# A change to a kernel

A Trainium2 kernel in Tile. Each change is traced through the code before it is run; then its result is given, and at the end why.

## The inputs

From the reference program:

~~~python
kernel_name = 'mk_gps_d2_gnn_r16_b4cb25'
~~~

The reference program's inputs, by name, type and shape:

~~~text
x: float32 [6250, 256]
src: int32 [106250]
dst: int32 [106250]
L0_gnn_W: float32 [256, 8, 32]
L0_gnn_att_src: float32 [8, 32]
L0_gnn_att_dst: float32 [8, 32]
L0_gnn_bias: float32 [256]
L0_mix_Wqkv: float32 [768, 256]
L0_mix_ln1_g: float32 [256]
L0_mix_ln1_b: float32 [256]
L0_mix_W1: float32 [256, 256]
L0_mix_b1: float32 [256]
L0_mix_W2: float32 [256, 256]
L0_mix_b2: float32 [256]
L0_mix_ln2_g: float32 [256]
L0_mix_ln2_b: float32 [256]
L0_ffn_router_w: float32 [8, 256]
L0_ffn_w1: float32 [8, 256, 256]
L0_ffn_b1: float32 [8, 256]
L0_ffn_w2: float32 [8, 256, 256]
L0_ffn_b2: float32 [8, 256]
L1_gnn_W1: float32 [4, 64, 256]
L1_gnn_a1: float32 [4, 128]
L1_gnn_W2: float32 [256, 256]
L1_gnn_a2: float32 [512]
L1_mix_W_qkv: float32 [256, 768]
L1_mix_b_qkv: float32 [768]
L1_mix_W_out: float32 [256, 256]
L1_mix_b_out: float32 [256]
L1_ffn_W1: float32 [256, 1024]
L1_ffn_b1: float32 [1024]
L1_ffn_Wg: float32 [1024, 8]
L1_ffn_bg: float32 [8]
L1_ffn_Wd: float32 [8, 1024, 256]
L1_ffn_bd: float32 [8, 256]
~~~

## The kernel

This version passes the check below. Parts that the changes do not touch are left out, as marked.

~~~python
import math
from contextlib import ExitStack
import concourse.bass as bass
import concourse.tile as tile
from concourse import mybir
from concourse._compat import with_exitstack
from concourse.masks import make_identity
F32 = mybir.dt.float32
F32R = mybir.dt.float32r
BF = mybir.dt.bfloat16
I32 = mybir.dt.int32
AF = mybir.ActivationFunctionType
ALU = mybir.AluOpType
AX = mybir.AxisListType
PSUM = bass.MemoryType.PSUM
DRAM = bass.MemoryType.DRAM
P = 128
N = 6250
D = 256
E = 106250
NB = 49
NP = NB * P
BL = N - (NB - 1) * P
NT = 18
NPC = 3
NH = NT // NPC
CAP = NT * P
TW = 264
MT = 7 * P
EC = 831
CH = [3] * 15 + [2] * 2
SC = [20, 16, 13]
SCM = max(SC)
CM = max(CH)
CW = CM * P
FM = 2
FW = FM * P
NEG = -1e30
PAD_DST = 1 << 20
AHEAD = 2
def ap_of(ap, offset, dims):
    return bass.AP(tensor=ap.tensor, offset=ap.offset + offset, ap=[list(d) for d in dims])
class Filler:
    def __init__(self):
        self.q = []
        self.first = []
        self.free = True
    def add(self, gen):
        self.q.append(gen)
    def add_first(self, gen):
        self.first.append(gen)
    def run(self, budget):
        while budget > 0 and (self.q or self.first):
            if self.first and self.free:
                for cost in self.first.pop(0):
                    budget -= abs(cost)
                continue
            try:
                cost = next(self.q[0])
                self.free = cost < 0
                budget -= abs(cost)
            except StopIteration:
                self.q.pop(0)
                self.free = True
    def drain(self):
        self.run(1e30)
@with_exitstack
def gps_kernel(ctx, tc, I, out, dbg=None):
    nc = tc.nc
    V, S_, G, TE, SP = nc.vector, nc.scalar, nc.gpsimd, nc.tensor, nc.sync
    dram = ctx.enter_context(tc.tile_pool(name="dram", bufs=1, space=DRAM))
    const = ctx.enter_context(tc.tile_pool(name="const", bufs=1))
    ps = ctx.enter_context(tc.tile_pool(name="ps", bufs=1, space=PSUM))
    def bank(tag):
        return ps.tile([P, 512], F32, tag=tag, bufs={"agg": 2, "sm": 2, "mm": 4}[tag], name=tag)
    ident = const.tile([P, P], F32, name="ident")
    make_identity(nc, ident)
    iota_row = const.tile([P, P], F32, name="iota_row")
    iota_col = const.tile([P, 1], F32, name="iota_col")
    ones = const.tile([P, P], F32, name="ones")
    V.memset(ones[:], 1.0)
    eps5 = const.tile([P, 1], F32, name="eps5")
    V.memset(eps5[:], 1e-5)
    tie = const.tile([P, 8], F32, name="tie")
    srcx = const.tile([P, NB, NT], I32, name="srcx")
    nov = const.tile([P, 1], I32, name="nov")
    keep = const.tile([P, NB], F32, name="keep")
    rel = const.tile([P, NB, NT], BF, name="rel")
    iota_bf = const.tile([P, P], BF, name="iota_bf")
    rfm = const.tile([P, NB, NT], BF, name="rfm")
    rbm = const.tile([P, NB, NT], BF, name="rbm")
    fm = const.tile([P, NB, NT], BF, name="fm")
    lm = const.tile([P, NB, NT], BF, name="lm")
    adp0 = const.tile([P, NB, 24], BF, name="adp0")
    adp1 = const.tile([P, NB, 12], BF, name="adp1")
    adp2 = const.tile([P, NB, 3], BF, name="adp2")
    mv0 = const.tile([P, NB, 2], F32, name="mv0")
    rs0 = const.tile([P, NB], F32, name="rs0")
    nm0 = const.tile([P, NB], F32, name="nm0")
    relT = dram.tile([NB, NT, P], BF, name="relT")
    rmask = dram.tile([2, NB, P], F32, name="rmask")
    dcopy = dram.tile([P, EC], I32, name="dcopy")
    table0 = dram.tile([2 * NP, TW], F32, name="table0")
    table1 = dram.tile([2 * NP, TW], F32, name="table1")
    meta = dram.tile([MT, 4], I32, name="meta")
    xmid = dram.tile([NP, D], F32, name="xmid")
    xmix = dram.tile([NP, D], F32, name="xmix")
    xn3 = [dram.tile([n * P, D], F32, name=f"xn3_{i}") for i, n in enumerate(SC)]
    xres = dram.tile([NP, D], F32, name="xres")
    ybuf = [dram.tile([(n + 7) * P, D], F32, name=f"ybuf_{i}") for i, n in enumerate(SC)]
    sp = ctx.enter_context(tc.tile_pool(name="sp", bufs=2))
    chunks = []
    for n in CH:
        chunks.append((sum(CH[:len(chunks)]), n))
    NC = len(CH)
# ... lines 116 to 123 left out
    def split(hi, lo, src):
        S_.activation(hi, src, AF.Copy)
        V.tensor_sub(lo, src, hi.bitcast(F32))
    def mm3(o, ah, al, bh, bl, start, stop):
        TE.matmul(o, ah, bh, start=start, stop=False)
        TE.matmul(o, ah, bl, start=False, stop=False)
        TE.matmul(o, al, bh, start=False, stop=stop)
    def stats(mv, x, n):
        st = sp.tile([P, CM, 6], F32, tag="bnst", bufs=2, name="bnst")
        for j in range(n):
            V.bn_stats(out=st[:, j, :], in_=x[:, j, :])
            V.bn_aggr(out=mv[:, j, :], in_=st[:, j, :])
    def rstd_of(r, nm, mv):
        S_.activation(r, mv[:, :, 1], AF.Sqrt, bias=eps5[:])
        V.reciprocal(r, r)
        V.scalar_tensor_tensor(nm, mv[:, :, 0], -1.0, r, op0=ALU.mult, op1=ALU.mult)
    def normed(o, x, r, nm, n):
        for j in range(n):
            S_.activation(o[:, j, :], x[:, j, :], AF.Identity, bias=nm[:, j:j + 1], scale=r[:, j:j + 1])
    def layernorm(o, x, n):
        mv = sp.tile([P, CM, 2], F32, tag="mv", bufs=2, name="mv")
        r = sp.tile([P, 2, CM], F32, tag="rstd", bufs=3, name="rstd")
        stats(mv, x, n)
        rstd_of(r[:, 0, :n], r[:, 1, :n], mv[:, :n])
        normed(o, x, r[:, 0], r[:, 1], n)
    def bcast_row(pool, name, src, width, q=None):
        t = pool.tile([P, width], F32, tag=name, name=name)
        (q or SP).dma_start(t[:], ap_of(src, 0, [[0, P], [1, width]]))
        return t
    def col_vec(pool, name, src, k):
        t = pool.tile([P, k], F32, tag=name, name=name)
        SP.dma_start(t[:], src.rearrange("(k p) -> p k", p=P))
        return t
    def kd(ap):
        return ap.rearrange("(k p) n -> p k n", p=P)
    def load_kd(pool, name, src, n, tag=None):
        t = pool.tile([P, 2, n], F32, tag=tag or name, name=name)
        SP.dma_start(t[:], kd(src))
        return t
    def split_w(pool, name, t, n):
        hi = pool.tile([P, 2, n], F32R, tag=name + "h", bufs=1, name=name + "h")
        lo = pool.tile([P, 2, n], F32R, tag=name + "l", bufs=1, name=name + "l")
        split(hi[:], lo[:], t)
        return hi, lo
    def fold(pool, dst, w, att, H):
        for k in range(2):
            pr = pool.tile([P, D], F32, tag="fold", name="fold")
            V.tensor_tensor(out=pr[:], in0=w[:, k, :D], in1=att[:], op=ALU.mult)
            V.tensor_reduce(out=dst[:, k, :], in_=pr[:].rearrange("p (h d) -> p h d", h=H), axis=AX.X, op=ALU.add)
    def transp(pool, name, xt, n, bufs=1, w=None):
        w = w or (CW if n > 1 else P)
        hi = pool.tile([P, 2, w], F32R, tag=name + "h", bufs=bufs, name=name + "h")
        lo = pool.tile([P, 2, w], F32R, tag=name + "l", bufs=bufs, name=name + "l")
        for k in range(2):
            pt_ = bank("mm")
            for j in range(n):
                TE.transpose(pt_[:, j * P:(j + 1) * P], xt[:, j, k * P:(k + 1) * P], ident[:])
            split(hi[:, k, :n * P], lo[:, k, :n * P], pt_[:, :n * P])
        return hi, lo
    def rows_of(ap, b0, n):
        return ap[b0 * P:(b0 + n) * P, :].rearrange("(j p) f -> p j f", p=P)
    def load_nodes(t, src, b0, n):
        if b0 + n == NB and src is I["x"]:
            V.memset(t[:, n - 1, :], 0.0)
            SP.dma_start(t[:BL, n - 1, :], src[(NB - 1) * P:N, :])
            n -= 1
        if n:
            SP.dma_start(t[:, :n], rows_of(src, b0, n))
    def bc(v, n):
        return v[:, None, :].to_broadcast([P, n, D])
    def top(c, pl, n, ntop):
        sh = [P, n, 8]
        def t_(tag, w=8):
            return sp.tile([P, CM, w], F32, tag=tag, bufs=2, name=tag)[:, :n, :]
# ... lines 198 to 231 left out
    def edge_ranges(pp):
        ir = pp.tile([P, P], I32, name="ir")
# ... lines 234 to 236 left out
        ic = pp.tile([P, 1], I32, name="ic")
# ... lines 238 to 240 left out
        d0 = pp.tile([P, 1], I32, name="d0")
        SP.dma_start(d0[:], ap_of(dst_p, 1, [[EC, P], [1, 1]]))
        SP.dma_start(dcopy[:], ap_of(dst_p, 1, [[EC, P], [1, EC]]))
        d0f = pp.tile([P, 1], F32, name="d0f")
        V.tensor_copy(d0f[:], d0[:])
        thr = pp.tile([P, P], F32, name="thr")
        V.tensor_scalar(thr[:], iota_row[:], float(P), None, op0=ALU.mult)
        lt = pp.tile([P, P], F32, name="lt")
        V.tensor_scalar(lt[:], thr[:], d0f[:, 0:1], None, op0=ALU.is_gt)
        pq = bank("sm")
        TE.matmul(pq[:P, 0:1], lt[:], ones[:, 0:1], start=True, stop=True)
        q = pp.tile([P, 1], F32, name="q")
        V.tensor_scalar(q[:], pq[:, 0:1], -1.0, 0.0, op0=ALU.add, op1=ALU.max)
        qi = pp.tile([P, 1], I32, name="qi")
        V.tensor_copy(qi[:], q[:])
        drow = pp.tile([P, EC], I32, name="drow")
        G.indirect_dma_start(out=drow[:], out_offset=None, in_=dcopy[:],
                             in_offset=bass.IndirectOffsetOnAxis(ap=qi[:, 0:1], axis=0))
        drf = pp.tile([P, EC], BF, name="drf")
        thc = pp.tile([P, 1], F32, name="thc")
        V.tensor_scalar(thc[:], iota_col[:], float(P), None, op0=ALU.mult)
        cnt = pp.tile([P, 1], F32, name="cnt")
        V.tensor_scalar(drf[:], drow[:], thc[:, 0:1], None, op0=ALU.is_lt)
        V.tensor_reduce(out=cnt[:], in_=drf[:], axis=AX.X, op=ALU.add)
        ptr = pp.tile([P, 1], F32, name="ptr")
        V.scalar_tensor_tensor(ptr[:], q[:], float(EC), cnt[:], op0=ALU.mult, op1=ALU.add)
        pt_ = bank("sm")
        TE.transpose(pt_[:1, :P], ptr[:, 0:1], ident[:])
        ptri = pp.tile([1, P], I32, name="ptri")
        V.tensor_copy(ptri[:], pt_[:1, :P])
        ptrf = pp.tile([1, P], F32, name="ptrf")
        V.tensor_copy(ptrf[:], pt_[:1, :P])
        pb = bank("sm")
        TE.matmul(pb[:, :P], ones[0:1, :], ptrf[:], start=True, stop=True)
        c = pp.tile([P, NB + 1], F32, name="c")
        V.tensor_copy(c[:], pb[:, :NB + 1])
        n_ = pp.tile([P, NB], F32, name="n_")
        V.tensor_sub(n_[:], c[:, 1:], c[:, :NB])
        V.tensor_scalar(keep[:], n_[:], float(CAP), None, op0=ALU.is_le)
        ni = pp.tile([P, NB], I32, name="ni")
# ... lines 281 to 283 left out
        k_ = pp.tile([P, NB], F32, name="k_")
        V.tensor_mul(k_[:], n_[:], keep[:])
        V.tensor_sub(n_[:], n_[:], k_[:])
        end = pp.tile([P, NB], F32, name="end")
# ... lines 288 to 290 left out
        mi = pp.tile([P, 7, 4], I32, name="mi")
        mt = pp.tile([P, 4], F32, name="mt")
        for k in range(7):
# ... lines 294 to 298 left out
            eq = pp.tile([P, 2, NB], F32, tag="eq", bufs=2, name="eq")
            for j, v in enumerate((n_[:], c[:, :NB])):
                V.scalar_tensor_tensor(eq[:, j, :], iota_row[:, :NB], mt[:, 2:3], v, op0=ALU.is_equal, op1=ALU.mult)
            se = pp.tile([P, 2], F32, tag="se", bufs=2, name="se")
# ... lines 303 to 308 left out
        zero = pp.tile([P, TW], F32, name="zero")
        V.memset(zero[:], 0.0)
        for t in (table0, table1):
            S_.dma_start(t[NP:].rearrange("(p j) w -> p j w", p=P), zero[:, None, :].to_broadcast([P, NB, TW]))
        return ptri
    def edge_loads(pp, ptri):
        dsth = pp.tile([P, NB, NT + 2], I32, name="dsth")
        srcr = pp.tile([P, NB, NT], I32, name="srcr")
        for b in range(NB):
            r = SP.value_load(ptri[0:1, b:b + 1], min_val=0, max_val=E)
            SP.dma_start(srcr[:, b, :], src_p[bass.ds(r, CAP)].rearrange("(p t) -> p t", t=NT))
            w = dst_p[bass.ds(r, CAP)]
            SP.dma_start(dsth[:, b, :], bass.AP(tensor=w.tensor, offset=w.offset, ap=[[NT, P], [1, NT + 2]]))
        return srcr, dsth
    GB = 7
    def edge_flags(pp, srcr, dsth, g):
        bs = slice(g * GB, (g + 1) * GB)
        kp = keep[:, bs, None]
        ov = pp.tile([P, GB], F32, tag="ov", bufs=2, name="ov")
        V.tensor_scalar(ov[:], keep[:, bs], -1.0, 1.0, op0=ALU.mult, op1=ALU.add)
        node = pp.tile([P, GB], F32, tag="node", bufs=2, name="node")
        V.tensor_scalar(node[:], iota_row[:, bs], float(P), iota_col[:, 0:1], op0=ALU.mult, op1=ALU.add)
        on = pp.tile([P, GB], F32, tag="on", bufs=2, name="on")
        V.tensor_mul(on[:], node[:], ov[:])
        V.tensor_tensor(out=srcx[:, bs, :], in0=srcr[:, bs, :], in1=kp.to_broadcast([P, GB, NT]), op=ALU.mult)
        x_ = pp.tile([P, GB], F32, tag="x_", bufs=2, name="x_")
        V.scalar_tensor_tensor(x_[:], ov[:], float(NP), on[:], op0=ALU.mult, op1=ALU.add)
        V.tensor_tensor(out=srcx[:, bs, 0], in0=srcx[:, bs, 0], in1=x_[:], op=ALU.add)
        df = pp.tile([P, GB, NT + 2], F32, tag="df", bufs=1, name="df")
# ... lines 338 to 344 left out
        base = pp.tile([P, GB], F32, tag="base", bufs=2, name="base")
        V.tensor_scalar(base[:], iota_row[:, bs], float(P), None, op0=ALU.mult)
        rf_ = pp.tile([P, GB, NT], F32, tag="rf_", bufs=1, name="rf_")
        V.tensor_sub(rf_[:], cur, base[:, :, None].to_broadcast([P, GB, NT]))
        V.tensor_copy(rel[:, bs, :], rf_[:])
        def flag(o, a, b2):
            V.tensor_tensor(out=o, in0=a, in1=b2, op=ALU.not_equal)
            V.tensor_scalar(o, o, NEG, None, op0=ALU.mult)
# ... lines 353 to 355 left out
        flag(rbm[:, bs, 0:NT - 1], cur[:, :, 0:NT - 1], cur[:, :, 1:NT])
        flag(fm[:, bs, :], cur, df[:, :, 0:1].to_broadcast([P, GB, NT]))
        flag(lm[:, bs, :], cur, df[:, :, NT + 1:NT + 2].to_broadcast([P, GB, NT]))
        rm = pp.tile([P, 2, GB], F32, tag="rm", bufs=2, name="rm")
        V.tensor_copy(rm[:, 0, :], fm[:, bs, NT - 1])
        V.tensor_copy(rm[:, 1, :], lm[:, bs, 0])
        pr = bank("sm")
        TE.transpose(pr[:2 * GB, :P], rm[:].rearrange("p a b -> p (a b)"), ident[:])
        rmT = pp.tile([2 * GB, P], F32, tag="rmT", bufs=2, name="rmT")
        S_.activation(rmT[:], pr[:2 * GB, :P], AF.Copy)
        for a in range(2):
            SP.dma_start(rmask[a, bs, :], rmT[a * GB:(a + 1) * GB, :])
        pr = bank("sm")
        TE.transpose(pr[:GB * NT, :P], rf_[:].rearrange("p a b -> p (a b)"), ident[:])
        rT = pp.tile([GB * NT, P], BF, tag="rT", bufs=2, name="rT")
        S_.activation(rT[:], pr[:GB * NT, :P], AF.Copy)
        SP.dma_start(relT[bs].rearrange("b t p -> (b t) p"), rT[:])
    vbuf = [const.tile([8, 2, P + 1], F32, name=f"vbuf{i}") for i in range(2)]
    for v in vbuf:
        V.memset(v[:, 0, 0:1], NEG)
        V.memset(v[:, 1, P:P + 1], NEG)
    nblk = [0]
    gp = None
    RB = 8
    def gat_gather(table, b):
        halves = []
        for h in range(NPC):
            rows = gp.tile([P, NH, TW], F32, tag="rows", bufs=RB, name="rows")
            for t in range(NH):
                G.indirect_dma_start(
                    out=rows[:, t, :], out_offset=None, in_=table[:],
                    in_offset=bass.IndirectOffsetOnAxis(ap=srcx[:, b, h * NH + t:h * NH + t + 1], axis=0))
            halves.append(rows)
        return halves
    def gat_pre(adp, b, H):
        stb = gp.tile([P, NT, P], BF, tag="stb", bufs=2, name="stb")
        SP.dma_start(stb[:], ap_of(relT[:], b * CAP, [[0, P], [P, NT], [1, P]]))
        V.tensor_scalar(stb[:], stb[:], iota_col[:, 0:1], None, op0=ALU.is_equal)
        rmt = gp.tile([8, 2, P], F32, tag="rmt", bufs=2, name="rmt")
        SP.dma_start(rmt[:H], ap_of(rmask[:], b * P, [[0, H], [NB * P, 2], [1, P]]))
        pad = bank("sm")
        for t in range(NT):
            TE.matmul(pad[:, t * 3 * H:(t + 1) * 3 * H], stb[:, t, :], adp[:, b, :3 * H], start=True, stop=True)
        ad = gp.tile([P, H, NT], F32, tag="adt", bufs=2, name="adt")
        V.tensor_reduce(out=ad, in_=pad[:, :NT * 3 * H].rearrange("p (t k h) -> p h t k", t=NT, k=3),
                        axis=AX.X, op=ALU.add)
        return ad, rmt
    def gat_scores(b, H, slope, rows, pre):
        ad, rmt = pre
        sh = [P, H, NT]
        e = gp.tile([P, H, NT], F32, tag="e", bufs=2, name="e")
        for h in range(NPC):
            hs = slice(h * NH, (h + 1) * NH)
            V.tensor_tensor(out=e[:, :, hs], in0=rows[h][:, :, D:D + H].rearrange("p t h -> p h t"),
                            in1=ad[:, :, hs], op=ALU.add)
        V.scalar_tensor_tensor(e, e, slope, e, op0=ALU.mult, op1=ALU.max)
        e2 = e[:].rearrange("p h t -> p (h t)")
        if H > 1:
            rf = gp.tile([P, H, NT], F32, tag="rf", bufs=2, name="rf")
            rb = gp.tile([P, H, NT], F32, tag="rb", bufs=2, name="rb")
            S_.activation(rf, rfm[:, b:b + 1, :].to_broadcast(sh), AF.Copy)
            S_.activation(rb, rbm[:, b:b + 1, :].to_broadcast(sh), AF.Copy)
            rf2 = rf.rearrange("p h t -> p (h t)")
            rb2 = rb.rearrange("p h t -> p (h t)")
        else:
            rf2, rb2 = rfm[:, b, :], rbm[:, b, :]
        f = gp.tile([P, H, NT], F32, tag="f", bufs=2, name="f")
        bk = gp.tile([P, H, NT], F32, tag="bk", bufs=2, name="bk")
        f2 = f.rearrange("p h t -> p (h t)")
        b2 = bk.rearrange("p h t -> p (h t)")
        V.tensor_tensor_scan(f2, rf2, e2, NEG, op0=ALU.add, op1=ALU.max)
        V.tensor_tensor_scan(b2[:, ::-1], rb2[:, ::-1], e2[:, ::-1], NEG, op0=ALU.add, op1=ALU.max)
        pc = bank("sm")
        TE.transpose(pc[:H, 0:P], f[:, :, NT - 1], ident[:])
        TE.transpose(pc[:H, P:2 * P], bk[:, :, 0], ident[:])
        vb = vbuf[nblk[0] % 2]
        nblk[0] += 1
        V.tensor_tensor_scan(vb[:H, 0, 1:P + 1], rmt[:H, 0, :], pc[:H, 0:P], NEG, op0=ALU.add, op1=ALU.max)
        V.tensor_tensor_scan(vb[:H, 1, 0:P][:, ::-1], rmt[:H, 1, ::-1], pc[:H, P:2 * P][:, ::-1], NEG,
                             op0=ALU.add, op1=ALU.max)
        TE.transpose(pc[:, 2 * P:2 * P + H], vb[:H, 0, 0:P], ident[:H, :H])
        TE.transpose(pc[:, 2 * P + H:2 * P + 2 * H], vb[:H, 1, 1:P + 1], ident[:H, :H])
        pb = pc[:, 2 * P:2 * P + 2 * H]
        V.tensor_tensor(out=f, in0=f, in1=bk, op=ALU.max)
        V.tensor_tensor(out=bk, in0=fm[:, b:b + 1, :].to_broadcast(sh),
                        in1=pb[:, 0:H, None].to_broadcast(sh), op=ALU.add)
        V.tensor_tensor(out=f, in0=f, in1=bk, op=ALU.max)
        V.tensor_tensor(out=bk, in0=lm[:, b:b + 1, :].to_broadcast(sh),
                        in1=pb[:, H:2 * H, None].to_broadcast(sh), op=ALU.add)
        V.tensor_tensor(out=f, in0=f, in1=bk, op=ALU.max)
        V.tensor_sub(e, e, f)
        return e
    def gat_block(b, H, slope, rows, pre):
        e = gat_scores(b, H, slope, rows, pre)
        pa = bank("agg")
        w = D + H if H > 1 else 258
        if H == 1:
            pe = gp.tile([P, NT], F32, tag="pe", bufs=2, name="pe")
            S_.activation(pe[:], e.rearrange("p h t -> p (h t)"), AF.Exp)
        for h in range(NPC):
            hs = slice(h * NH, (h + 1) * NH)
            s = gp.tile([P, NH, P], F32, tag="s", bufs=3, name="s")
            V.tensor_tensor(out=s[:], in0=iota_bf[:, None, :].to_broadcast([P, NH, P]),
                            in1=rel[:, b, hs, None].to_broadcast([P, NH, P]), op=ALU.is_equal)
            r = rows[h]
            if H > 1:
                S_.activation(r[:, :, D:D + H].rearrange("p t h -> p h t"), e[:, :, hs], AF.Exp)
                r4 = r[:, :, :D].rearrange("p t (h d) -> p t h d", h=H)
                V.tensor_tensor(out=r4, in0=r4,
                                in1=r[:, :, D:D + H, None].to_broadcast([P, NH, H, D // H]), op=ALU.mult)
            else:
                for t in range(NH):
                    S_.activation(s[:, t, :], s[:, t, :], AF.Copy, scale=pe[:, h * NH + t:h * NH + t + 1])
            for t in range(NH):
                TE.matmul(pa[:, :w], s[:, t, :], r[:, t, :w], start=(h == 0 and t == 0),
                          stop=(h == NPC - 1 and t == NH - 1))
        return pa
    def put_ad(adp, b, pst, c0, H):
        t = sp.tile([P, 8], F32, tag="adr", bufs=2, name="adr")[:, :H]
        V.tensor_copy(adp[:, b, 0:H], pst[:, c0:c0 + H])
        V.tensor_sub(t, pst[:, c0:c0 + H], adp[:, b, 0:H])
        V.tensor_copy(adp[:, b, H:2 * H], t)
        V.tensor_sub(t, t, adp[:, b, H:2 * H])
        V.tensor_copy(adp[:, b, 2 * H:3 * H], t)
    def overfull(table, adp, H, slope, den):
        with tc.tile_pool(name="ov", bufs=1) as op:
            def t_(tag, w, dt=F32):
                return op.tile([P, w], dt, tag=tag, name=tag)
# ... lines 484 to 487 left out
            with tc.For_i(0, n, 1) as i:
# ... lines 489 to 502 left out
                V.tensor_tensor(out=rl[:], in0=di[:], in1=mi[:, 1:2], op=ALU.subtract)
                s, sT, sb, sm = t_("os", P), t_("osT", P), t_("osb", P, BF), t_("osm", P)
                V.tensor_scalar(s[:], iota_row[:], rl[:, 0:1], None, op0=ALU.is_equal)
                pt_ = bank("sm")
                TE.transpose(pt_[:, :P], s[:], ident[:])
                V.tensor_copy(sT[:], pt_[:, :P])
                V.tensor_copy(sb[:], pt_[:, :P])
                V.tensor_scalar(sm[:], pt_[:, :P], -1.0, -NEG, op0=ALU.add, op1=ALU.mult)
                pad = bank("sm")
                TE.matmul(pad[:, :3 * H], sb[:], adp[:].rearrange("p b k -> p (b k)")[:, bass.ds(rb * (3 * H), 3 * H)],
                          start=True, stop=True)
                e, tm = t_("oe", H), t_("otm", H)
                V.tensor_reduce(out=e[:], in_=pad[:, :3 * H].rearrange("p (k h) -> p h k", k=3), axis=AX.X, op=ALU.add)
                V.tensor_add(e[:], e[:], row[:, D:D + H])
                V.scalar_tensor_tensor(e[:], e[:], slope, e[:], op0=ALU.mult, op1=ALU.max)
                for h in range(H):
                    dg, em = t_("odg", P), t_("oem", P)
                    V.tensor_scalar(dg[:], ident[:], e[:, h:h + 1], None, op0=ALU.mult)
                    pe = bank("mm")
                    TE.matmul(pe[:, :P], ones[:], dg[:], start=True, stop=True)
                    V.tensor_add(em[:], pe[:, :P], sm[:])
                    V.tensor_reduce(out=tm[:, h:h + 1], in_=em[:], axis=AX.X, op=ALU.max)
                mo, cb = t_("omo", H), t_("ocb", 1)
# ... lines 526 to 529 left out
                S_.activation(mo[:], mo[:], AF.Exp)
                pm = bank("sm")
                TE.matmul(pm[:, :H], sT[:], mx[:], start=True, stop=True)
                V.tensor_sub(e[:], e[:], pm[:, :H])
# ... lines 534 to 536 left out
                def heads(v):
                    return v[:, :D].rearrange("p (h d) -> p h d", h=H)
                def bc_(v):
                    return v.rearrange("p (h o) -> p h o", o=1).to_broadcast([P, H, D // H])
                V.tensor_tensor(out=heads(msg), in0=heads(row), in1=bc_(msg[:, D:]), op=ALU.mult)
                pa = bank("agg")
                TE.matmul(pa[:, :D + H], s[:], msg[:], start=True, stop=True)
                V.tensor_tensor(out=heads(acc), in0=heads(acc), in1=bc_(mo[:]), op=ALU.mult)
# ... lines 545 to 553 left out
    def den0(o, a):
        V.tensor_scalar(o, a, 1e-16, None, op0=ALU.add)
    def den1(o, a):
        V.tensor_scalar(o, a, 1e-30, None, op0=ALU.max)
    def attention(table, adp, H, slope, done, filler, budget):
        rows = {b: gat_gather(table, b) for b in range(AHEAD)}
        pre = {0: gat_pre(adp, 0, H)}
        for b in range(NB):
            if b + AHEAD < NB:
                rows[b + AHEAD] = gat_gather(table, b + AHEAD)
            if b + 1 < NB:
                pre[b + 1] = gat_pre(adp, b + 1, H)
            done(b, gat_block(b, H, slope, rows.pop(b), pre.pop(b)))
            filler.run(budget(b))
    fl = Filler()
    pro_cm = tc.tile_pool(name="pro", bufs=1)
    pro = pro_cm.__enter__()
    pp_cm = tc.tile_pool(name="prep", bufs=1)
    pp = pp_cm.__enter__()
    xs = pro.tile([P, NB, D], F32, bufs=1, name="xs")
# ... lines 574 to 576 left out
    wt = pro.tile([P, 2, 272], F32, tag="wld", bufs=1, name="wt")
# ... lines 578 to 581 left out
    kvh = pro.tile([P, 2, 512], F32R, name="kvh")
    kvl = pro.tile([P, 2, 512], F32R, name="kvl")
    for i in range(2):
        cs = slice(i * D, (i + 1) * D)
        wt = pro.tile([P, 2, 272], F32, tag="wld", bufs=1, name="wkv")
# ... lines 587 to 593 left out
    ves = [pro.tile([P, 2, 130], F32, tag=f"ve{i}", bufs=1, name=f"ve{i}") for i in range(2)]
    for v in ves:
        V.memset(v[:, :, P:P + 1], 1.0)
    pkv = [bank("agg") for _ in range(2)]
    for ci in range(NC):
        b0, n = chunks[ci]
        normed(xs[:, b0:b0 + n], xs[:, b0:b0 + n], rs0[:, b0:b0 + n], nm0[:, b0:b0 + n], n)
        xh, xl = transp(pro, "pxt", xs[:, b0:b0 + n], n, 2)
        for j in range(n):
            b = b0 + j
            js = slice(j * P, (j + 1) * P)
            kr = BL if b == NB - 1 else P
            ph = bank("mm")
            for k in range(2):
                mm3(ph[:, :272], xh[:, k, js], xl[:, k, js], w0h[:, k, :], w0l[:, k, :], k == 0, k == 1)
            ht = pro.tile([P, 264], F32, tag="ht", bufs=2, name="ht")
            S_.activation(ht[:], ph[:, :264], AF.Copy)
            put_ad(adp0, b, ph, 264, 8)
            SP.dma_start(table0[b * P:(b + 1) * P, :], ht[:])
            pk = bank("mm")
            for k in range(2):
                mm3(pk[:, :512], xh[:, k, js], xl[:, k, js], kvh[:, k, :], kvl[:, k, :], k == 0, k == 1)
            ex = pro.tile([P, D], F32, tag="ex", bufs=2, name="ex")
            S_.activation(ex[:], pk[:, :D], AF.Exp)
            ke = pro.tile([P, D], F32, tag="ke", bufs=2, name="ke")
# ... lines 619 to 627 left out
    kvbd = const.tile([P, 2, 132], F32, name="kvbd")
# ... lines 629 to 637 left out
    with tc.tile_pool(name="w0", bufs=1, reuse_waits="tile") as wp, \
            tc.tile_pool(name="g0", bufs=1, reuse_waits="tile") as gp:
        tw_cm = tc.tile_pool(name="tw0", bufs=2, reuse_waits="tile")
# ... lines 641 to 648 left out
        g2 = bcast_row(wp, "g2", I["L0_mix_ln2_g"], D)
# ... lines 650 to 652 left out
        w1h = wp.tile([P, 8, 2, D], F32R, name="w1h")
        w1l = wp.tile([P, 8, 2, D], F32R, name="w1l")
        w2e = wp.tile([P, 8, 2, D], F32, name="w2e")
# ... lines 656 to 659 left out
        b1e = wp.tile([P, 8, 2], F32, name="b1e")
        SP.dma_start(b1e[:], I["L0_ffn_b1"].rearrange("e (k p) -> p e k", p=P))
        b2e = wp.tile([8, D], F32, name="b2e")
        SP.dma_start(b2e[:], I["L0_ffn_b2"])
        wt = tw.tile([P, 2, 272], F32, tag="wld1", bufs=1, name="wt1")
# ... lines 665 to 669 left out
        dp_cm = tc.tile_pool(name="d0", bufs=1, reuse_waits="tile")
        dp = dp_cm.__enter__()
        accs = {}
        def mix0(ci):
            b0, n = chunks[ci]
            nt = n * P
            x = dp.tile([P, CM, D], F32, tag="cx", bufs=3, name="cx")
            accs[ci] = x
            load_nodes(x, I["x"], b0, n)
            xn = dp.tile([P, CM, D], F32, tag="cxn", name="cxn")
# ... lines 680 to 682 left out
            qt = dp.tile([P, 2, CW], F32, tag="qt", name="qt")
            for m in range(2):
                pq_ = bank("mm")
                for k in range(2):
                    mm3(pq_[:, :nt], qh[:, k, m * P:(m + 1) * P], ql[:, k, m * P:(m + 1) * P],
                        xh[:, k, :nt], xl[:, k, :nt], k == 0, k == 1)
                ex = dp.tile([P, CW], F32, tag="he", bufs=2, name="exq")
# ... lines 690 to 693 left out
            u = dp.tile([P, CM, D], F32, tag="u", name="u")
            for j in range(n):
                pt_ = bank("mm")
                for c in range(2):
                    TE.matmul(pt_[:, c * 132:(c + 1) * 132], qt[:, c, j * P:(j + 1) * P], kvbd[:, c, :],
                              start=True, stop=True)
                pv = pt_[:, :264].rearrange("p (c n) -> p c n", c=2)
                z = sp.tile([P, 2, 4], F32, tag="z", bufs=2, name="z")
                V.tensor_scalar(z[:], pv[:, :, P:P + 4], 1e-6, None, op0=ALU.add)
# ... lines 703 to 713 left out
            hm = dp.tile([P, 2, CW], F32, tag="qt", name="hm")
            for m in range(2):
                ph_ = bank("mm")
                for k in range(2):
                    mm3(ph_[:, :nt], m1h[:, k, m * P:(m + 1) * P], m1l[:, k, m * P:(m + 1) * P],
# ... lines 719 to 722 left out
            for j in range(n):
                py = bank("mm")
                for k in range(2):
                    TE.matmul(py[:, :D], hm[:, k, j * P:(j + 1) * P], m2[:, k, :], start=(k == 0), stop=(k == 1))
# ... lines 727 to 733 left out
        def gat0_done(b, pa):
# ... lines 735 to 737 left out
            rd = sp.tile([P, 8], F32, tag="rd", bufs=2, name="rd")
            V.tensor_scalar(rd[:], pa[:, D:D + 8], 1e-16, None, op0=ALU.add)
            V.reciprocal(rd[:], rd[:])
            t = dp.tile([P, D], F32, tag="gt", bufs=2, name="gt")
# ... lines 742 to 750 left out
        def moe(ci):
# ... lines 752 to 754 left out
            xn = dp.tile([P, CM, D], F32, tag="cxn", name="cxn2")
# ... lines 756 to 758 left out
            yield .25 * n
            pl = bank("sm")
            for j in range(n):
                i = 0
# ... lines 763 to 767 left out
            cmb = sp.tile([P, CM, 8], F32, tag="cmb", bufs=2, name="cmb")
            top(cmb[:, :n], pl[:, :n * 8].rearrange("p (j e) -> p j e", e=8), n, 2)
            yield .9 * n
            pcT = bank("sm")
            for j in range(n):
                TE.transpose(pcT[:8, j * P:(j + 1) * P], cmb[:, j, :], ident[:])
            cT = sp.tile([8, CW], F32, tag="cT", bufs=1, name="cT")
            S_.activation(cT[:, :nt], pcT[:8, :nt], AF.Copy)
            for j in range(n):
                pb_ = bank("mm")
                TE.matmul(pb_[:, :D], cT[:, j * P:(j + 1) * P], b2e[:], start=True, stop=True)
                V.tensor_add(acc[:, j, :], acc[:, j, :], pb_[:, :D])
                yield .5
            for e in range(8):
                h = dp.tile([P, 2, CW], F32, tag="he", bufs=2, name="he")
                for m in range(2):
                    ph_ = bank("mm")
                    for k in range(2):
                        ms = slice(m * P, (m + 1) * P)
# ... lines 787 to 790 left out
                for j in range(n):
                    py = bank("mm")
                    for k in range(2):
                        TE.matmul(py[:, :D], h[:, k, j * P:(j + 1) * P], w2e[:, e, k, :],
# ... lines 795 to 802 left out
            xn = dp.tile([P, CM, D], F32, tag="cxn", name="cxn3")
# ... lines 804 to 806 left out
            for j in range(n):
                ph = bank("mm")
                for k in range(2):
                    js = slice(j * P, (j + 1) * P)
                    mm3(ph[:, :264], xh[:, k, js], xl[:, k, js], z1h[:, k, :], z1l[:, k, :], k == 0, k == 1)
                ht = dp.tile([P, TW], F32, tag="ht", bufs=2, name="ht1")
# ... lines 813 to 823 left out
    with tc.tile_pool(name="w1", bufs=1, reuse_waits="tile") as wp, \
            tc.tile_pool(name="g1", bufs=1, reuse_waits="tile") as gp:
        tw_cm = tc.tile_pool(name="tw1", bufs=2, reuse_waits="tile")
        tw = tw_cm.__enter__()
        wt = tw.tile([P, 2, 272], F32, tag="wld", bufs=1, name="wt2")
# ... lines 829 to 832 left out
        wq = tw.tile([P, 2, 3 * D], F32, bufs=1, name="wq1")
        SP.dma_start(wq[:], kd(I["L1_mix_W_qkv"]))
        wo = load_kd(wp, "wo", I["L1_mix_W_out"], D)
        mean = tw.tile([P, 4], F32, bufs=1, name="mean")
# ... lines 837 to 846 left out
        mb = tw.tile([P, 2], F32, bufs=1, name="mb")
# ... lines 848 to 857 left out
        wvT = tw.tile([P, 2, D], F32, bufs=1, name="wvT")
        for k in range(2):
            pt_ = bank("mm")
            for c in range(2):
                TE.transpose(pt_[:, c * P:(c + 1) * P], wq[:, c, 2 * D + k * P:2 * D + (k + 1) * P], ident[:])
            S_.activation(wvT[:, k, :], pt_[:, :D], AF.Copy)
        wvo = tw.tile([P, 2, D], F32, bufs=1, name="wvo")
        for m in range(2):
            po = bank("mm")
            for k in range(2):
                TE.matmul(po[:, :D], wvT[:, k, m * P:(m + 1) * P], wo[:, k, :], start=(k == 0), stop=(k == 1))
            S_.activation(wvo[:, m, :], po[:, :D], AF.Copy)
        voh, vol = split_w(wp, "vo", wvo[:], D)
        bo = bcast_row(wp, "bo1", I["L1_mix_b_out"], D)
        po = bank("mm")
        for k in range(2):
            TE.matmul(po[:, :D], bv_c[:, k:k + 1].to_broadcast([P, P]), wo[:, k, :], start=(k == 0), stop=(k == 1))
        V.tensor_add(bo[:], bo[:], po[:, :D])
        tw_cm.__exit__(None, None, None)
        dp_cm = tc.tile_pool(name="d1", bufs=2, reuse_waits="tile")
        dp = dp_cm.__enter__()
        csq = wp.tile([P, 2], F32, name="csq")
        V.memset(csq[:], 0.0)
        kvs = wp.tile([P, 2, 258], F32, name="kvs")
        kvo = wp.tile([P, 2, 257], F32, name="kvo")
        def xnorm1(ci):
            b0, n = chunks[ci]
            x = dp.tile([P, CM, D], F32, tag="cx", bufs=2, name="cx1")
            SP.dma_start(x[:, :n], rows_of(xmid, b0, n))
            xn = dp.tile([P, CM, D], F32, tag="cxn", bufs=1, name="cxn1")
            normed(xn, x, rs0[:, b0:b0 + n], nm0[:, b0:b0 + n], n)
            return x, transp(dp, "xt", xn, n)
        def kv1():
            pkv = [bank("mm") for _ in range(2)]
            for ci in range(NC):
                b0, n = chunks[ci]
# ... lines 894 to 897 left out
                for j in range(n):
                    kr = BL if b0 + j == NB - 1 else P
                    js = slice(j * P, (j + 1) * P)
                    pk = bank("mm")
                    for k in range(2):
                        mm3(pk[:, :512], xh[:, k, js], xl[:, k, js], kv1h[:, k, :], kv1l[:, k, :], k == 0, k == 1)
                    kc = dp.tile([P, D], F32, tag="kc", bufs=2, name="kc")
                    V.tensor_add(kc[:], pk[:, :D], bk[:])
                    k2 = dp.tile([P, D], F32, tag="k2", bufs=2, name="k2")
                    f = sp.tile([P, 2], F32, tag="f1", bufs=2 * CM, name="f1")
# ... lines 908 to 911 left out
                    ve = dp.tile([P, 258], F32, tag="ve1", bufs=2, name="ve1")
                    S_.activation(ve[:, :D], pk[:, D:], AF.Copy, scale=f[:, 0:1])
                    V.tensor_copy(ve[:, D:D + 1], f[:, 0:1])
                    k2s = dp.tile([P, D], F32, tag="k2s", bufs=2 * CM, name="k2s")
# ... lines 916 to 921 left out
                    yield 2.2
                pcs = bank("sm")
                for c in range(2):
                    for j in range(n):
# ... lines 926 to 938 left out
            kvT = dp.tile([P, 2, D], F32, tag="kvT", bufs=1, name="kvT")
            for k in range(2):
                pt_ = bank("mm")
                for c in range(2):
                    TE.transpose(pt_[:, c * P:(c + 1) * P], kvs[:, c, k * P:(k + 1) * P], ident[:])
                S_.activation(kvT[:, k, :], pt_[:, :D], AF.Copy)
            V.memset(kvo[:, :, D:D + 1], 1.0)
            for m in range(2):
                po = bank("mm")
                for k in range(2):
                    TE.matmul(po[:, :D], kvT[:, k, m * P:(m + 1) * P], wo[:, k, :], start=(k == 0), stop=(k == 1))
                S_.activation(kvo[:, m, :D], po[:, :D], AF.Copy)
            yield 4.
        def mix1(ci):
# ... lines 953 to 956 left out
            q2 = dp.tile([P, 2, CW], F32, tag="q2", bufs=1, name="q2")
            qq = dp.tile([P, 2, CW], F32, tag="qq", bufs=1, name="qq")
            for m in range(2):
                pq_ = bank("mm")
                ms = slice(m * P, (m + 1) * P)
                for k in range(2):
# ... lines 963 to 965 left out
                yield .33 * n
            pn = bank("sm")
            for j in range(n):
                for m in range(2):
                    TE.matmul(pn[:, j:j + 1], qq[:, m, j * P:(j + 1) * P], ones[:, 0:1], start=(m == 0), stop=(m == 1))
            nrm = sp.tile([P, CM], F32, tag="nrm", bufs=2, name="nrm")
# ... lines 972 to 974 left out
            for j in range(n):
                js = slice(j * P, (j + 1) * P)
                pt_ = bank("mm")
                for k in range(2):
                    TE.matmul(pt_[:, :257], q2[:, k, js], kvo[:, k, :], start=(k == 0), stop=(k == 1))
                f = sp.tile([P, 2], F32, tag="f2", bufs=2, name="f2")
                V.tensor_scalar(f[:, 0:1], pt_[:, D:D + 1], 1e-7, None, op0=ALU.add)
                V.reciprocal(f[:, 0:1], f[:, 0:1])
                V.tensor_scalar(f[:, 1:2], f[:, 0:1], nrm[:, j:j + 1], 1e-12, op0=ALU.mult, op1=ALU.max)
                V.reciprocal(f[:, 1:2], f[:, 1:2])
                V.tensor_mul(f[:, 1:2], f[:, 1:2], f[:, 0:1])
                V.scalar_tensor_tensor(x[:, j, :], pt_[:, :D], f[:, 1:2], x[:, j, :], op0=ALU.mult, op1=ALU.add)
                po_ = bank("mm")
                for k in range(2):
                    mm3(po_[:, :D], xh[:, k, js], xl[:, k, js], voh[:, k, :], vol[:, k, :], k == 0, k == 1)
# ... lines 990 to 992 left out
        def gat1_done(b, pa):
            rd = sp.tile([P, 8], F32, tag="rd", bufs=2, name="rd1")
            V.tensor_scalar(rd[:, :4], pa[:, D:D + 4], 1e-30, None, op0=ALU.max)
            V.reciprocal(rd[:, :4], rd[:, :4])
            t = dp.tile([P, 1, D], F32, tag="gt", bufs=2, name="gt1")
# ... lines 998 to 1000 left out
            ex = dp.tile([P, 1, D], F32, tag="gx", bufs=2, name="gx1")
# ... lines 1002 to 1004 left out
            xh, xl = transp(dp, "zt", t, 1, 2)
            pz = bank("mm")
            for k in range(2):
                mm3(pz[:, :258], xh[:, k, :], xl[:, k, :], z2h[:, k, :], z2l[:, k, :], k == 0, k == 1)
            zt = dp.tile([P, TW], F32, tag="zrow", bufs=2, name="zrow")
# ... lines 1010 to 1019 left out
    RB = 7
    overfull(table0, adp2, 1, 0.01, den1)
    with tc.tile_pool(name="w2", bufs=1, reuse_waits="tile") as wp, \
            tc.tile_pool(name="g2", bufs=1, reuse_waits="tile") as gp:
        dp_cm = tc.tile_pool(name="d2", bufs=1, reuse_waits="tile")
        dp = dp_cm.__enter__()
        f1h = wp.tile([P, 2, 1024], F32R, name="f1h")
        f1l = wp.tile([P, 2, 1024], F32R, name="f1l")
        for q_ in range(4):
            t = dp.tile([P, 2, D], F32, tag="hf", name="fwl")
# ... lines 1030 to 1032 left out
        wg = wp.tile([P, 8, 8], F32, name="wg")
        SP.dma_start(wg[:], kd(I["L1_ffn_Wg"]))
        bg = bcast_row(wp, "bg", I["L1_ffn_bg"], 8)
        bd = wp.tile([8, D], F32, name="bd")
        SP.dma_start(bd[:], I["L1_ffn_bd"])
        wd = wp.tile([P, 8, 8, D], F32, name="wd")
# ... lines 1039 to 1041 left out
        tri = wp.tile([P, P], BF, name="tri")
        V.tensor_scalar(tri[:], iota_row[:], iota_col[:, 0:1], None, op0=ALU.is_gt)
        onesb = wp.tile([P, P], BF, name="onesb")
        V.memset(onesb[:], 1.0)
        ntile = wp.tile([P, 32], F32, name="ntile")
        V.tensor_copy(ntile[:], iota_row[:, :32])
        nsh = wp.tile([P, 8, SCM], F32, name="nsh")
        V.memset(nsh[:], 1.0)
        V.memset(nsh[:, :, 0:1], 0.0)
        pw = wp.tile([P, NB], F32, name="pw")
        accs = {}
        masks = {}
        def acc2(ci):
            b0, n = chunks2[ci]
            accs[ci] = dp.tile([P, FM, D], F32, tag="cx", bufs=3, name="cx2")
            SP.dma_start(accs[ci][:, :n], rows_of(xmix, b0, n))
        def sc_of(b):
            return next(i for i in range(len(SC)) if sc0[i] <= b < sc0[i] + SC[i])
        def gat2_done(b, pa):
            ci = next(i for i in range(len(chunks2)) if chunks2[i][0] <= b < chunks2[i][0] + chunks2[i][1])
# ... lines 1062 to 1065 left out
            rd = sp.tile([P, 8], F32, tag="rd", bufs=2, name="rd2")
# ... lines 1067 to 1074 left out
        def hidden(h, xh, xl, nt):
            for m in range(8):
                ph_ = bank("mm")
                ms = slice(m * P, (m + 1) * P)
                for k in range(2):
                    mm3(ph_[:, :nt], f1h[:, k, ms], f1l[:, k, ms], xh[:, k, :nt], xl[:, k, :nt], k == 0, k == 1)
                S_.activation(h[:, m, :nt], ph_[:, :nt], AF.Gelu, bias=fb1[:, m:m + 1])
                yield .33 * nt / P
        def gate(ci):
# ... lines 1084 to 1086 left out
            xn = dp.tile([P, FM, D], F32, tag="cxn", bufs=1, name="cxnf")
            layernorm(xn, acc, n)
            s = sc_of(b0)
            SP.dma_start(rows_of(xn3[s], b0 - sc0[s], n), xn[:, :n])
            xh, xl = transp(dp, "xt", xn, n, 1, FW)
            yield .25 * n
            h = dp.tile([P, 8, FW], F32, tag="hf", name="hf")
            yield from hidden(h, xh, xl, nt)
            pl = bank("sm")
            for j in range(n):
                for k in range(8):
                    TE.matmul(pl[:, j * 8:(j + 1) * 8], h[:, k, j * P:(j + 1) * P], wg[:, k, :],
                              start=(k == 0), stop=(k == 7))
            lg = sp.tile([P, FM, 8], F32, tag="lgt", bufs=2, name="lgt")
            V.tensor_tensor(out=lg[:, :n], in0=pl[:, :n * 8].rearrange("p (j e) -> p j e", e=8),
                            in1=bg[:, None, :].to_broadcast([P, n, 8]), op=ALU.add)
            cmb = sp.tile([P, FM, 8], F32, tag="cmb", bufs=2, name="cmbf")
            top(cmb[:, :n], lg[:, :n], n, 1)
            V.tensor_reduce(out=pw[:, b0:b0 + n], in_=cmb[:, :n], axis=AX.X, op=ALU.add)
            s = sc_of(b0)
            if b0 == sc0[s]:
                masks[s] = dp.tile([P, SCM, 8], BF, tag="mk", bufs=2, name="mk")
            V.tensor_scalar(masks[s][:, b0 - sc0[s]:b0 - sc0[s] + n, :], cmb[:, :n], 0.0, None, op0=ALU.is_gt)
            pcT = bank("sm")
            for j in range(n):
                TE.transpose(pcT[:8, j * P:(j + 1) * P], cmb[:, j, :], ident[:])
            cT = sp.tile([8, FW], F32, tag="cT", bufs=1, name="cTf")
            S_.activation(cT[:, :nt], pcT[:8, :nt], AF.Copy)
            yield 2.0 * n
            for j in range(n):
                pb_ = bank("mm")
                TE.matmul(pb_[:, :D], cT[:, j * P:(j + 1) * P], bd[:], start=True, stop=True)
                V.tensor_add(acc[:, j, :], acc[:, j, :], pb_[:, :D])
            SP.dma_start(rows_of(xres, b0, n), acc[:, :n])
            yield .5 * n
        def experts(s):
            nb, bb = SC[s], sc0[s]
            T = nb + 7
            mk = masks.pop(s)
            mf = mk[:, :nb, :].rearrange("p b e -> p (b e)")
            pw_ = bank("sm")
            TE.matmul(pw_[:, :nb * 8], tri[:], mf, start=True, stop=True)
            pt_ = bank("sm")
            TE.matmul(pt_[:, :nb * 8], onesb[:], mf, start=True, stop=True)
            def t_(tag, shape, dt=F32, bufs=1):
                return dp.tile(shape, dt, tag=tag, bufs=bufs, name=tag)
            tot = t_("rt_tot", [P, 8, SCM])
            V.tensor_copy(tot[:, :, :nb], pt_[:, :nb * 8].rearrange("p (b e) -> p e b", e=8))
            if nb < SCM:
                V.memset(tot[:, :, nb:], 0.0)
            inc = t_("rt_inc", [P, 8, SCM])
            V.tensor_tensor_scan(inc[:].rearrange("p e b -> p (e b)"), nsh[:].rearrange("p e b -> p (e b)"),
                                 tot[:].rearrange("p e b -> p (e b)"), 0.0, op0=ALU.mult, op1=ALU.add)
            cti = t_("rt_cti", [P, 8], I32)
            V.tensor_scalar(cti[:], inc[:, :, SCM - 1], 127.0, None, op0=ALU.add)
            V.tensor_scalar(cti[:], cti[:], 7, None, op0=ALU.arith_shift_right)
            ct = t_("rt_ct", [P, 8])
            V.tensor_copy(ct[:], cti[:])
            end = t_("rt_end", [P, 8])
            V.tensor_tensor_scan(end[:], ones[:, :8], ct[:], 0.0, op0=ALU.mult, op1=ALU.add)
            st = t_("rt_st", [P, 8])
            V.tensor_sub(st[:], end[:], ct[:])
            V.tensor_scalar(st[:], st[:], float(P), None, op0=ALU.mult)
            V.tensor_sub(inc[:], inc[:], tot[:])
            V.tensor_tensor(out=inc[:], in0=inc[:], in1=st[:, :, None].to_broadcast([P, 8, SCM]), op=ALU.add)
            V.tensor_tensor(out=inc[:, :, :nb], in0=inc[:, :, :nb],
                            in1=pw_[:, :nb * 8].rearrange("p (b e) -> p e b", e=8), op=ALU.add)
            V.tensor_tensor(out=inc[:, :, :nb], in0=inc[:, :, :nb],
                            in1=mk[:, :nb, :].rearrange("p b e -> p e b"), op=ALU.mult)
            slot = t_("rt_slot", [P, SCM])
            V.tensor_reduce(out=slot[:, :nb], in_=inc[:, :, :nb].rearrange("p e b -> p b e"), axis=AX.X, op=ALU.add)
            sli = t_("rt_sli", [P, SCM], I32, 2)
            V.tensor_copy(sli[:, :nb], slot[:, :nb])
            ki = t_("rt_ki", [P, SCM], I32)
            V.tensor_scalar(ki[:, :nb], sli[:, :nb], 7, None, op0=ALU.arith_shift_right)
            kf = t_("rt_kf", [P, SCM])
            V.tensor_copy(kf[:, :nb], ki[:, :nb])
            pf = t_("rt_pf", [P, SCM])
            V.scalar_tensor_tensor(pf[:, :nb], kf[:, :nb], -float(P), slot[:, :nb], op0=ALU.mult, op1=ALU.add)
            te = t_("rt_te", [P, 32, 7])
            V.tensor_tensor(out=te[:, :T], in0=ntile[:, :T, None].to_broadcast([P, T, 7]),
                            in1=end[:, None, :7].to_broadcast([P, T, 7]), op=ALU.is_ge)
            tf = t_("rt_tf", [P, 32])
# ... lines 1170 to 1172 left out
            yield 3.0
            pp_ = bank("sm")
            for j in range(nb):
                oh = t_("rt_oh", [P, P], F32, 2)
# ... lines 1177 to 1186 left out
            def fetch(g):
                n = min(FM, T - g)
                xgs[g] = dp.tile([P, FM, D], F32, tag="xg", bufs=2, name="xg")
                for i in range(n):
                    G.indirect_dma_start(out=xgs[g][:, i, :], out_offset=None, in_=xn3[s][:],
                                         in_offset=bass.IndirectOffsetOnAxis(ap=node[:, g + i:g + i + 1], axis=0))
            fetch(0)
            yield 3.
            for g in range(0, T, FM):
# ... lines 1196 to 1200 left out
                h = dp.tile([P, 8, FW], F32, tag="hf", name="hx")
                yield from hidden(h, xh, xl, n * P)
                for i in range(n):
                    r = TE.value_load(ti[0:1, g + i:g + i + 1], min_val=0, max_val=7 * 8 * D)
                    py = bank("mm")
                    for k in range(8):
                        TE.matmul(py[:, :D], h[:, k, i * P:(i + 1) * P], wdf[:, bass.ds(r + k * D, D)],
                                  start=(k == 0), stop=(k == 7))
                    yt = dp.tile([P, D], F32, tag="yt", bufs=2, name="yt")
# ... lines 1210 to 1212 left out
            for j in range(nb):
                b = bb + j
                yg = dp.tile([P, D], F32, tag="yg", bufs=2, name="yg")
                G.indirect_dma_start(out=yg[:], out_offset=None, in_=ybuf[s][:],
                                     in_offset=bass.IndirectOffsetOnAxis(ap=sli[:, j:j + 1], axis=0))
                xr = dp.tile([P, D], F32, tag="xr", bufs=2, name="xr")
# ... lines 1219 to 1227 left out
def layout(a):
    import numpy as np
    c = np.ascontiguousarray
    pad = 4096
    o = {k: a[k] for k in (
        "x", "L0_gnn_bias", "L0_mix_b1", "L0_mix_b2", "L0_mix_ln1_g", "L0_mix_ln1_b", "L0_mix_ln2_g", "L0_mix_ln2_b",
        "L0_ffn_w1", "L0_ffn_w2", "L0_ffn_b1", "L0_ffn_b2", "L1_gnn_a2", "L1_mix_W_qkv", "L1_mix_b_qkv",
        "L1_mix_W_out", "L1_mix_b_out", "L1_ffn_W1", "L1_ffn_b1", "L1_ffn_Wg", "L1_ffn_bg", "L1_ffn_Wd", "L1_ffn_bd")}
    src, dst = a["src"], a["dst"]
    o["src"] = np.concatenate([src, np.zeros(pad, src.dtype)])
    o["dst"] = np.concatenate([np.full(1, -1, dst.dtype), dst, np.full(pad, PAD_DST, dst.dtype)])
    o["L0_gnn_W"] = a["L0_gnn_W"].reshape(D, D)
    o["L0_gnn_att_src"] = a["L0_gnn_att_src"].reshape(D)
# ... lines 1241 to 1249 left out
    o["L1_gnn_W2T"] = a["L1_gnn_W2"].T
    return {k: c(v) for k, v in o.items()}
def kernel(**inputs):
    import numpy as np
# ... lines 1254 to 1257 left out
    for name, a in layout({k: np.asarray(v) for k, v in inputs.items()}).items():
        arrays[f"in_{name}_dram"] = a
        args[name] = nc.dram_tensor(f"in_{name}_dram", a.shape, mybir.dt.from_np(a.dtype), kind="ExternalInput").ap()
    out = nc.dram_tensor("out_0_dram", (N, D), F32, kind="ExternalOutput").ap()
    with tile.TileContext(nc, schedule_with_timeline_sim=True) as tc:
        gps_kernel(tc, args, {"out": out})
    r = run_bass_kernel_spmd(nc, [arrays], core_ids=[0])
    return r.results[0]["out_0_dram"]
~~~

## The check

Each version is built for the chip and then run in the instruction-level simulator with its race detector on. The run must end, and the outputs must be finite and agree with the reference within bounds. A version can fail by a data race, a semaphore race, a deadlock, NaN or inf, wrong values, a read of memory that it has not written, or a refusal by the build. The simulator fills memory that was never written with NaN and refuses most reads of bytes that still belong to an earlier tile. Tile gives a tile its slot at its first write; tiles of one tag take their slots in the order in which the code first writes them, while other ready work may be reordered; a deadlock over slots is found when the kernel is built. The race detector takes semaphore waits and drains, with what follows from them, as order. Queue order serves between TensorE's matmuls and transposes, except in the row-tile case below; on another engine it does not order a compute instruction's write after an earlier compute instruction's read, whatever the distance. It also counts as data races, when nothing orders them, two engines on one PSUM bank and 32-partition quadrant, reads included; two matmuls from different row tiles of one tiling mode into one bank and quadrant; and two Pool instructions in which different Q7 cores both read or both write the same 16 partitions, the cores being counted from each operand's start partition. A wait on an engine's compute instruction covers its earlier compute instructions. Most reads of SBUF or PSUM bytes last written under another tensor's name are refused, padding included.

## Change 1, to the kernel above

~~~diff
--- before.py
+++ after.py
@@ -72,7 +72,7 @@
     const = ctx.enter_context(tc.tile_pool(name="const", bufs=1))
     ps = ctx.enter_context(tc.tile_pool(name="ps", bufs=1, space=PSUM))
     def bank(tag):
-        return ps.tile([P, 512], F32, tag=tag, bufs={"agg": 2, "sm": 2, "mm": 4}[tag], name=tag)
+        return ps.tile([P, 512], F32, tag=tag, bufs={"agg": 2, "at": 2, "sm": 1, "mm": 3}[tag], name=tag)
     ident = const.tile([P, P], F32, name="ident")
     make_identity(nc, ident)
     iota_row = const.tile([P, P], F32, name="iota_row")
@@ -393,7 +393,7 @@
         V.tensor_scalar(stb[:], stb[:], iota_col[:, 0:1], None, op0=ALU.is_equal)
         rmt = gp.tile([8, 2, P], F32, tag="rmt", bufs=2, name="rmt")
         SP.dma_start(rmt[:H], ap_of(rmask[:], b * P, [[0, H], [NB * P, 2], [1, P]]))
-        pad = bank("sm")
+        pad = bank("at")
         for t in range(NT):
             TE.matmul(pad[:, t * 3 * H:(t + 1) * 3 * H], stb[:, t, :], adp[:, b, :3 * H], start=True, stop=True)
         ad = gp.tile([P, H, NT], F32, tag="adt", bufs=2, name="adt")
@@ -425,7 +425,7 @@
         b2 = bk.rearrange("p h t -> p (h t)")
         V.tensor_tensor_scan(f2, rf2, e2, NEG, op0=ALU.add, op1=ALU.max)
         V.tensor_tensor_scan(b2[:, ::-1], rb2[:, ::-1], e2[:, ::-1], NEG, op0=ALU.add, op1=ALU.max)
-        pc = bank("sm")
+        pc = bank("at")
         TE.transpose(pc[:H, 0:P], f[:, :, NT - 1], ident[:])
         TE.transpose(pc[:H, P:2 * P], bk[:, :, 0], ident[:])
         vb = vbuf[nblk[0] % 2]
@@ -1125,8 +1125,8 @@
             mk = masks.pop(s)
             mf = mk[:, :nb, :].rearrange("p b e -> p (b e)")
             pw_ = bank("sm")
+            pt_ = pw_[:, 256:]
             TE.matmul(pw_[:, :nb * 8], tri[:], mf, start=True, stop=True)
-            pt_ = bank("sm")
             TE.matmul(pt_[:, :nb * 8], onesb[:], mf, start=True, stop=True)
             def t_(tag, shape, dt=F32, bufs=1):
                 return dp.tile(shape, dt, tag=tag, bufs=bufs, name=tag)
~~~

### Trace

1. The hunks, in order.
 - `bank`: tags become agg 2, at 2, sm 1, mm 3. Tag `at` is new, sm loses one slot and mm loses one.
 - `gat_pre`: `pad` moves from sm to at.
 - `gat_scores`: `pc` moves from sm to at.
 - `experts`: `pt_` is no longer its own bank. It is `pw_[:, 256:]`, made before the first matmul.

2. Space: 2+2+1+3 = 8 banks of 2 KiB, and before it was 2+2+4 = 8. The Trainium skill's PSUM page gives 8 banks per partition, so the total fits exactly. Every printed `bank(...)` call uses agg, at, sm or mm, all of them keys of the dictionary.

3. Tag at in `attention`. The order of first writes is pad0, pad1, pc0, pad2, pc1, pad3, and so on. pad0 is released by its `V.tensor_reduce(out=ad, ...)`, and pad1 likewise. pc0 therefore takes pad0's slot, and pad2 takes pad1's. pc1 needs pc0 or pad2 to be finished; pc0's last reads are the `pb[:, 0:H, None]` and `pb[:, H:2 * H, None]` adds, which precede block 1 in code. At b=48 no pad is made and only pc48 is. Nothing here waits for a later tile.

4. Contents of at. For H=8, pad covers 18*24 = 432 columns, and pc reaches 2*128+16 = 272. Only the written rows `[:H]` and columns are read: `pc[:H, 0:P]`, `pc[:H, P:2 * P]`, then the 2H columns from 256, all after the transposes. No old contents are read.

5. One slot for sm: does printed code hold two sm tiles at once? In `edge_ranges`, pq ends with the write of q, pt_ ends with ptri and ptrf, and pb comes after that. In `edge_flags`, the first pr is copied to rmT before the second is made. In `overfull`, pt_ is consumed by sT, sb and sm, pad by the reduce into e, and pm comes later. In `moe`, pl goes to `top` before `pcT`. In `gate`, pl goes to lg, then pcT to cT. No printed pair overlaps.

6. Can a suspended generator hold sm while the main loop asks for it? `gate` reads pcT into cT before `yield 2.0 * n`. `experts` reads pw_ in the add into inc before `yield 3.0`. `moe` reads pl before `yield .9 * n`. The main loop's own needs, pad and pc, now sit in at. Even a `pp_` held over a yield would not block them. The hidden lines of the done functions, of `kv1` around pcs and of `experts` around pp_ cannot be judged.

7. Three slots for mm: `kv1` makes `pkv = [bank("mm") for _ in range(2)]` and appears to keep both through its loop over chunks, across `yield 2.2`. Does one remaining slot suffice? At ci=0 the transp banks and pk come first. The pkv tiles take slots at their own first write, so at most pk plus two, 3, are live. In a middle trip with n=3, transp writes pt_ for k=0, `split` reads it, then k=1 reuses it. pk is next; its readers are kc and ve, and the next pk follows them. Peak is 2+1 = 3.

8. Interleaving with that: `gat1_done` runs between yields and uses transp's pt_, then pz, one after the other. pk has no pending reader that depends on those, since kc and ve precede the yield. In `Filler`, a positive cost sets `free` to False, so the `first` generators stay out while kv1 is suspended at 2.2. After the loop, kvT and kvo use pt_ and po singly. No cycle is visible.

9. Other mm users: `mix0`, `moe`, `mix1`, `hidden` and the prologue use one or two banks in succession. In `mix1`, pt_ ends at the x update before po_, and `overfull` uses one pe per head. Three slots hold all of these.

10. The merged bank in `experts`: SC is 20, 16, 13, so nb*8 is 160, 128, 104. pw_ covers columns 0..159 and pt_ covers 256..415, under 512 and disjoint. Does the second `start=True` harm the first result? The PSUM page says `first_mm` clears the bits of the bank, not the data. pw_ is one complete matmul and nothing accumulates onto it later, so its values stay.

11. Could VectorE read the bank while TensorE writes it? Both matmuls precede the copy into tot and the add into inc. The copy waits for the later matmul, and matmuls complete in program order. The next sm tile waits for the tile's last read, the inc add. Each Vector instruction has a single PSUM input. Slicing the slice and `.rearrange("p (b e) -> p e b")` keep 160 valid columns, so the operands are legal.

12. Weighing: the riskiest change is mm at three slots under the two long-lived pkv banks. It closes because kc and ve finish with pk before `yield 2.2`, giving a peak of three. The shared bank closes on disjoint columns and single-shot matmuls. What is left is a hidden line that needs more sm or mm tiles at once than the tag has slots, which would be a deadlock at build. The forecast is a pass.

Verdict before the run: it passes the check (chance of passing: 84 in 100).

### Result

The version passed the check.

## Why change 1 passed

A near version deadlocked:

~~~text
DeadlockException: Deadlock detected!
Tile rt_nid_36872 (needed by I-36873, InstTensorScalarPtr from kernel.py::1179) is waiting for a slot of tag 'rt_nid' (without tag= or offset=, a tile's tag is its name) of pool 'd2' (bufs=2); all of that tag's slots are held by rt_nid_36858, rt_nid_36865.
Tile xr_41921 (needed by I-41922, InstDMACopy from kernel.py::1219) is waiting for a slot of tag 'xr' (without tag= or offset=, a tile's tag is its name) of pool 'd2' (bufs=2); all of that tag's slots are held by xr_41905, xr_41913.
[cut]
~~~

From that version to this one:

~~~diff
--- before.py
+++ after.py
@@ -1126,6 +1126,6 @@
             mf = mk[:, :nb, :].rearrange("p b e -> p (b e)")
             pw_ = bank("sm")
+            pt_ = pw_[:, 256:]
             TE.matmul(pw_[:, :nb * 8], tri[:], mf, start=True, stop=True)
-            pt_ = bank("sm")
             TE.matmul(pt_[:, :nb * 8], onesb[:], mf, start=True, stop=True)
             def t_(tag, shape, dt=F32, bufs=1):
~~~

The tightest place is `experts`. With tag sm at one slot, `pw_` is written by its matmul and not read until the add into `inc` with `in1=pw_[:, :nb * 8]`. The copy into `tot` needs `pt_` before that. In the near version `pt_ = bank("sm")` asks for a second sm tile. It waits for the slot of `pw_`, whose release needs the add into `inc`, which needs `tot`, which needs `pt_`: a cycle. The near version ended in `DeadlockException: Deadlock detected!`. The printed part names only tags `rt_nid` and `xr` of pool `d2`; the sm entry is not in it, so those two are likely tiles stuck behind the cycle, and the differing lines supply the cause.

Here `pt_ = pw_[:, 256:]` puts both products in one tile. With `SC = [20, 16, 13]`, `nb * 8` is at most 160, so the columns are 0 to 159 and 256 to 415 of 512. The PSUM page states that `first_mm` clears written bits over the bank, not data, and each product is a single matmul, so the second `start=True` leaves the first result intact. That sm holds one tile is the code's rule, and that a deadlock over slots is found at build is the check's.

On a chip. No chip run of this version is shown, and a pass in the simulator leaves that open.

The trace in hindsight. The forecast was right. Steps 10 and 11 decided it: disjoint columns, single matmuls, both before the copy into `tot`. The trace never said that two separate sm tiles would deadlock here, the reason for the last hunk; step 5 found no overlapping pair because that hunk had merged the only one seen. Step 3 gives the order of first writes as pad0, pad1, pc0, pad2, pc1, pad3, which matches `pre[b + 1]` made before `gat_block(b, ...)`. Step 7's peak of 2+1 = 3 mm banks agrees with the code printed. Steps 6 and 12 left doubts on hidden lines, step 6 naming those in the done functions, `kv1` and `experts`; the pass settles that none of them deadlocks over slots in this build.

To carry over. When a PSUM tag is cut to one slot, look for two tiles of it that one consumer chain needs together. If they are merged into one bank, check that the columns are disjoint and that no accumulation group is still open when the second `start=True` is issued.
